# A change to a kernel

A Trainium2 kernel in raw Bass. Each change is traced through the code before it is run; then its result is given, and at the end why.

## The inputs

From the reference program:

~~~python
kernel_name = 'mk_gnn_preln_d4_gnn_r32_426ea2'
~~~

The reference program's inputs, by name, type and shape:

~~~text
x: float32 [3125, 128]
src: int32 [50000]
dst: int32 [50000]
edge_attr_64: float32 [50000, 64]
L0_gnn_W: float32 [128, 128]
L0_gnn_b: float32 [128]
L0_gnn_gamma: float32 [128]
L0_gnn_beta: float32 [128]
L1_gnn_Wq: float32 [128, 128]
L1_gnn_bq: float32 [128]
L1_gnn_Wk: float32 [128, 128]
L1_gnn_bk: float32 [128]
L1_gnn_Wv: float32 [128, 128]
L1_gnn_bv: float32 [128]
L1_gnn_We: float32 [64, 128]
L1_gnn_Wskip: float32 [128, 128]
L1_gnn_bskip: float32 [128]
L1_gnn_g1: float32 [128]
L1_gnn_b1: float32 [128]
L1_gnn_g2: float32 [128]
L1_gnn_b2: float32 [128]
L1_gnn_Wf1: float32 [128, 512]
L1_gnn_bf1: float32 [512]
L1_gnn_Wf2: float32 [512, 128]
L1_gnn_bf2: float32 [128]
L2_gnn_fc1_w: float32 [384, 128]
L2_gnn_attn_l1: float32 [3, 128]
L2_gnn_attn_r1: float32 [3, 128]
L2_gnn_res1_w: float32 [384, 128]
L2_gnn_bias1: float32 [3, 128]
L2_gnn_fc2_w: float32 [128, 384]
L2_gnn_attn_l2: float32 [1, 128]
L2_gnn_attn_r2: float32 [1, 128]
L2_gnn_res2_w: float32 [128, 384]
L2_gnn_bias2: float32 [1, 128]
L3_gnn_Wl0: float32 [128, 128]
L3_gnn_Wr0: float32 [128, 128]
L3_gnn_b0: float32 [128]
L3_gnn_g0: float32 [128]
L3_gnn_be0: float32 [128]
L3_gnn_rm0: float32 [128]
L3_gnn_rv0: float32 [128]
L3_gnn_Wl1: float32 [128, 128]
L3_gnn_Wr1: float32 [128, 128]
L3_gnn_b1: float32 [128]
L3_gnn_g1: float32 [128]
L3_gnn_be1: float32 [128]
L3_gnn_rm1: float32 [128]
L3_gnn_rv1: float32 [128]
~~~

## The kernel

This version passes the check below. Parts that the changes do not touch are left out, as marked.

~~~python
from contextlib import ExitStack
import concourse.bass as bass
import numpy as np
from concourse import mybir
F32 = mybir.dt.float32
BF16 = mybir.dt.bfloat16
I32 = mybir.dt.int32
ALU = mybir.AluOpType
ACT = mybir.ActivationFunctionType
AX_X = mybir.AxisListType.X
P = 128
N, E, D, ED = 3125, 50000, 128, 64
NT = -(-N // P)
# ... lines 14 to 16 left out
GC = 4
NG = -(-E // (P * GC))
CH = NG * GC
EP = CH * P
QA = 4
CQ = CH // QA
# ... lines 23 to 27 left out
BANK = 512
UNROLL = 4
PASSES = ("gcn", "attn", "gat1", "gat2", "sage1", "sage2")
WEIGHTED = {"attn": (H1, C1, 0.25), "gat1": (H2, D, 1.0), "gat2": (1, D, 1.0)}
# ... lines 32 to 37 left out
        self.base = {p: NG * i for i, p in enumerate(passes)}
    def at(self, p, q, r, back=0):
        return self.base[p] + 4 * q + (r - back + 1)
class RingSignal:
    def __init__(self, sems, passes, dmas=1):
        self.sems, self.ring, self.each = sems, len(sems), 16 * dmas
        self.base, self.total = {}, [0] * len(sems)
# ... lines 45 to 50 left out
    def at(self, p, q, r, before=0):
        use = q * (UNROLL // self.ring) + (r // self.ring + 1 - before)
        return use * self.each + self.base[p][r % self.ring]
# ... lines 54 to 56 left out
    def __init__(self, names, base, turns=1):
        assert len(set(names)) == len(names), names
        self.base, self.n = base, len(names)
        self.index = {name: i for i, name in enumerate(names)}
        self.end = base + turns * self.n
    def at(self, name, turn=0):
        return self.base + self.index[name] + turn * self.n
# ... lines 64 to 74 left out
def gnn_stack_kernel(nc, out, x, src, dst, edge_attr_64, **w):
    ctx = ExitStack()
    with ctx:
        def sb(name, shape, dt=F32):
            return ctx.enter_context(nc.sbuf_tensor(name, shape, dt))
        def sem(name):
            return ctx.enter_context(nc.semaphore(name))
        def hbm(name, shape, dt=F32):
            return nc.dram_tensor(name, shape, dt, kind="Internal").ap()
        esrc = hbm("esrc", [EP], I32)
        edst = hbm("edst", [P + EP], I32)
        attr_given = hbm("attr_given", [EP, ED])
        eattr = hbm("eattr", [EP, ED])
        breaks = hbm("breaks", [EP + P])
# ... lines 89 to 96 left out
        ends = {p: hbm(f"ends_{p}", [EP + P, width(p)]) for p in PASSES}
        carry = {p: hbm(f"carry_{p}", [CH + P, width(p)]) for p in PASSES}
        ident = sb("ident", [P, P])
        ones = sb("ones", [P, P])
        upper = sb("upper", [P, P])
        iota_row = sb("iota_row", [P, P])
        iota_i = sb("iota_i", [P, P], I32)
        dst_f = sb("dst_f", [P, CH])
# ... lines 105 to 110 stand in the diff
        carries = sb("carries", [CQ, QA, CH])
        spread = sb("spread", [H1, H1, CQ])
        deg = sb("deg", [P, 2, NT])
        norm = sb("norm", [P, 2, NT])
        cnt_r = sb("cnt_r", [P, NT])
        tot = sb("tot", [P, NT])
# ... lines 117 to 123 stand in the diff
        pad_i = sb("pad_i", [P, 4], I32)
        def row_of(key, n=D):
            return sb("r_" + key, [P, n])
# ... lines 127 to 174 left out
        first_rows = carve(agg, {"first": (CQ, (QA, D), F32)})["first"]
# ... lines 176 to 182 left out
        src_r, dst_r, prev_r, src_rf, dst_rf, brk_r = (prep[k] for k in ("src_r", "dst_r", "prev_r", "src_rf", "dst_rf", "brk_r"))
        after, after_i, part_i, lo_f, hi_f = (prep[k] for k in ("after", "after_i", "part_i", "lo_f", "hi_f"))
# ... lines 185 to 197 left out
        last_m = sb("last_m", [H1, CH])
        last_c = sb("last_c", [CQ, QA, H1])
# ... lines 200 to 214 left out
        gw = edge_part(CQ, QA, CH)
        z_rows = edge_part(CQ, QA, H2 * (D + 1))
        r_rows = edge_part(CQ, QA, H2 * (D + 1))
# ... lines 218 to 220 left out
        src_k, dst_k, dst_kf, rank = (by_block[k] for k in ("src_k", "dst_k", "dst_kf", "rank"))
        rank_i, pay, attr_k = (by_block[k] for k in ("rank_i", "pay", "attr_k"))
        by_node = carve(scratch, {k: (P, (NP,), F32) for k in ("nodes", "held", "run")})
        nodes, held, run = (by_node[k] for k in ("nodes", "held", "run"))
        ps = ctx.enter_context(nc.psum_tensor("ps", [P, 8 * BANK], F32))
# ... lines 226 to 232 left out
        s_steps = sem("s_steps")
# ... lines 234 to 237 left out
        starts_in = RingSignal([sem(f"starts_in{i}") for i in range(4)], ("attn",))
        attr_in = RingSignal([sem(f"attr_in{i}") for i in range(4)], ("attn",))
# ... lines 240 to 246 left out
        attr_t_done = GroupSignal(sem("attr_t_done"), ("attn",))
        attr_sb_done = GroupSignal(sem("attr_sb_done"), ("attn",))
        e_done = GroupSignal(sem("e_done"), ("attn",))
        kve_done = GroupSignal(sem("kve_done"), ("attn",))
# ... lines 251 to 260 left out
        same_f_done = GroupSignal(sem("same_f_done"), wp)
        sum_done = GroupSignal(sem("sum_done"), PASSES)
# ... lines 263 to 269 stand in the diff
        s_agg = sem("s_agg")
        chains = {}
        total = [0]
        def chain(key, names, turns=1):
            chains[key] = Steps(names, total[0], turns)
            total[0] = chains[key].end
        wt = [f"wt{i}" for i in range(16)]
        chain("prep", ["consts", "pads", "pads_out", "edges_in", "look_lt", "look_sum", "look_ps", "look_i",
# ... lines 278 to 286 stand in the diff
        for p in PASSES:
            heads = [[f"{s}{h}" for s in ("fb", "d")] + [f"e{h}", f"g{h}", f"r{h}"]
                     for h in range(WEIGHTED[p][0])] if p in WEIGHTED else [["r"]]
            pre = ["lc_ps", "lc_sb"] if p in WEIGHTED else []
            if p in WEIGHTED:
                chain("s_" + p, ["starts", "firsts"] + (["er_in", "er_ps", "er_sb"] if p != "attn" else []))
# ... lines 293 to 323 left out
        def _(sp):
            loads = [0]
            def load(dst_ap, src_ap):
                sp.dma_start(dst_ap, src_ap).then_inc(s_load, 16)
                loads[0] += 16
# ... lines 329 to 357 left out
            full = N // P * P
# ... lines 359 to 361 left out
            load(esrc[0:E].rearrange("(a n) -> a n", a=16), src.rearrange("(a n) -> a n", a=16))
            load(edst[P:P + E].rearrange("(a n) -> a n", a=16), dst.rearrange("(a n) -> a n", a=16))
            sp.wait_ge(s_steps, c.at("pads_out"))
            load(edst[0:P].rearrange("(p a) -> p a", a=1), pad_i[:, 0:1])
            npad = EP - E
            for d_ap, o in ((esrc, 0), (edst, P)):
# ... lines 368 to 388 stand in the diff
            stored = [0]
            def stores(cc, j, pairs):
# ... lines 391 to 402 left out
            split = tab_b[:, :, :, :].rearrange("p k s c -> p k (s c)")
            table_loop("n0", lambda j: [(node_rows(row_tab["gcn"], j), split)])
# ... lines 405 to 426 stand in the diff
                            sp.wait_ge(max_done.sem, max_done.at(p, q, r, 4))
                        g = q * UNROLL + r
                        v = breaks[bass.ds(g * (GC * P), GC * P + 1)]
# ... lines 430 to 465 left out
                else:
                    over_groups(sp, [(0, load_group), (4 if p == "attn" else 5, store_ends)])
# ... lines 468 to 479 stand in the diff
            table_loop("n_gcn", lambda j: [(node_rows(q_tab, j), tab[:, :, 0:D]),
                                           (node_rows(row_tab["attn"], j), tab[:, :, D:3 * D])])
            edge_pass("attn")
# ... lines 483 to 492 left out
            sp.wait_ge(s_steps, chains["n_sage2"].end)
# ... lines 494 to 497 left out
        def _(pool):
# ... lines 499 to 503 left out
            g.memset(zrow[:, :], 0.0)
# ... lines 505 to 507 left out
            g.memset(pad_i[:, 0:1], -1)
            g.memset(pad_i[:, 1:2], NP - 1)
# ... lines 510 to 516 stand in the diff
            g.affine_select(out=upper[:, :], in_=upper[:, :], compare_op=ALU.is_ge, fill=0.0, base=0,
                            pattern=[[1, P]], channel_multiplier=-1).then_inc(s_steps, 1)
            pool.wait_ge(s_steps, c.at("sort_in"))
            unsorted_pool = pool.value_load(unsorted_i[0:1, 0:1], min_val=0, max_val=EP)
            with pool.If(unsorted_pool > 0):
                pool.wait_ge(s_fill, FILLS)
                full = E // P * P
                pool.dma_start(attr_given[0:E, :], edge_attr_64).then_inc(s_sort_dma, 16)
                pool.dma_start(attr_given[E:E + P, :], zrow[:, 0:ED]).then_inc(s_sort_dma, 16)
                pool.dma_start(attr_given[E + P:EP, :], zrow[0:EP - E - P, 0:ED]).then_inc(s_sort_dma, 16)
                pool.dma_start(src_k[:, :], esrc.rearrange("(p i) -> p i", p=P)).then_inc(s_sort_dma, 16)
                pool.dma_start(dst_k[:, :], edst[P:P + EP].rearrange("(p i) -> p i", p=P)).then_inc(s_sort_dma, 16)
                g.iota(run[:, :].bitcast(I32), pattern=[[1, NP]], base=0, channel_multiplier=0).then_inc(s_sort_pool, 1)
                pool.wait_ge(s_sort_pool, 1)
                pool.wait_ge(s_sort_dma, 5 * 16)
            pool.sem_inc(s_steps, 1)
            pool.wait_ge(s_steps, c.at("sort_move"))
            with pool.If(unsorted_pool > 0):
                v_given = attr_given.rearrange("(p i g) c -> i p g c", p=P, g=GC)
                with pool.Fori(0, NG) as i:
# ... lines 537 to 539 left out
                    g.tensor_copy(pay[:, 2:5, :], rank_i[:, :, edges]).then_inc(s_sort_pool, 1)
                    pool.dma_start(attr_k[:, :, :], v_given[bass.ds(i, 1)].rearrange("i p g c -> (i p) g c"))\
                        .then_inc(s_sort_dma, 16)
                    pool.wait_ge(s_sort_pool, i + 2)
                    pool.wait_ge(s_sort_dma, i * (16 * (3 * GC + 1)) + 6 * 16)
                    apart(pool, s_apart_pool)
                    for k in range(GC):
                        for to, which, what in ((esrc.rearrange("(e a) -> e a", a=1), 2, pay[:, 0, k:k + 1]),
                                                (edst.rearrange("(e a) -> e a", a=1), 3, pay[:, 1, k:k + 1]),
                                                (eattr, 4, attr_k[:, k, :])):
                            g.indirect_dma_start(out=to, in_=what, in_offset=None, out_offset=bass.IndirectOffsetOnAxis(
# ... lines 551 to 560 stand in the diff
            gathered = [0]
            def edge_pass(p):
                W = width(p)
                weighted = p in WEIGHTED
                dst_tab = q_tab if p == "attn" else er_tab.get(p)
                dst_all = q_all if p == "attn" else er_all.get(p)
                def gather(q, r):
# ... lines 568 to 576 left out
                    for k in range(GC):
# ... lines 578 to 582 left out
                        g.indirect_dma_start(out=o, out_offset=None, in_=row_tab[p],
                                             in_offset=bass.IndirectOffsetOnAxis(ap=src_i[:, n:n + 1], axis=0))\
                         .then_inc(rows_in.of(r), 16)
                before = chains["n0"].end if p == "gcn" else chains["n_" + PASSES[PASSES.index(p) - 1]].end
# ... lines 587 to 595 stand in the diff
                                             in_offset=bass.IndirectOffsetOnAxis(ap=first_i[:, a:a + 1], axis=0))\
                         .then_inc(s_gather, 16)
                    gathered[0] += 16 * (NT + QA)
# ... lines 599 to 603 left out
                pool.wait_ge(s_steps, c.base + 1)
# ... lines 605 to 612 left out
                for t in range(NT):
                    g.indirect_dma_start(out=av[:, t, :], out_offset=None, in_=carry[p],
                                         in_offset=bass.IndirectOffsetOnAxis(ap=carry_i[:, t:t + 1], axis=0),
                                         compute_op=ALU.add).then_inc(s_gather, 16)
# ... lines 617 to 622 left out
        def _(act):
# ... lines 624 to 627 left out
            act.wait_ge(s_steps, chains["prep"].at("sort_in"))
            for t, parts in ((starts["attn"], 7), (starts["gat1"], 1), (starts["gat2"], 1)):
                n = EP * t.shape[1] // P // parts
# ... lines 631 to 642 stand in the diff
            def wt_copy():
                copy(fc1_t[:, :, :], ps[:, 0:384].rearrange("p (h n) -> p h n", h=3))
                copy(res1_t[:, :, :], bank(1)[:, 0:384].rearrange("p (h n) -> p h n", h=3))
# ... lines 646 to 654 left out
            def ln_act(c, j, pre):
                act.wait_ge(s_steps, c.at(pre + "sq", j))
                a.activation(sq[:, :, :], y[:, :, :], ACT.Square).then_inc(s_steps, 1)
                act.wait_ge(s_steps, c.at(pre + "sd", j))
# ... lines 659 to 677 left out
            act.wait_ge(s_fill, FILLS)
            def edge_pass(p):
                W = width(p)
# ... lines 681 to 694 left out
                def exps(q, r):
                    heads, _, scale = WEIGHTED[p]
# ... lines 697 to 718 left out
                if p in er_all:
# ... lines 720 to 722 left out
                    copy(er_c[:, :, 0:n].rearrange("p t c -> p c t"),
                         ps[:, 0:n * BANK].rearrange("p (c t) -> p c t", c=n)[:, :, 0:CH]).then_inc(s_steps, 1)
# ... lines 725 to 732 left out
                if weighted:
                    heads, _, scale = WEIGHTED[p]
                    act.wait_ge(s_steps, c.at("lc_sb"))
                    copy(last_c[:, :, 0:heads],
                                                        ps[0:CQ, 0:QA * heads].rearrange("p (a h) -> p a h", a=QA)).then_inc(s_steps, 1)
# ... lines 738 to 744 stand in the diff
            def t_copy(c, j, name, o, s):
                act.wait_ge(s_steps, c.at(name, j))
# ... lines 747 to 809 left out
        def _(pe):
            mm = nc.tensor.matmul
            c = chains["prep"]
            pe.wait_ge(s_steps, c.at("look_ps"))
            mm(ps[0:1, 0:1], falls[:, :], ones[0:CQ, 0:1], start=True, stop=True).then_inc(s_steps, 1)
            pe.wait_ge(s_steps, c.at("sort_pre"))
            unsorted_pe = pe.value_load(unsorted_i[0:1, 0:1], min_val=0, max_val=EP)
            for step, mat in (("sort_pre", upper), ("sort_tot", ones)):
                pe.wait_ge(s_steps, c.at(step))
                with pe.If(unsorted_pe > 0):
                    for n0 in range(0, NP, BANK):
                        n1 = min(n0 + BANK, NP)
                        mm(ps[:, n0:n1], mat[:, :], held[:, n0:n1], start=True, stop=True)
                pe.drain()
# ... lines 824 to 831 stand in the diff
                for s in range(2):
                    for k in range(UNROLL):
                        i = mm(ps[:, s * BANK:s * BANK + NT], hot_lo[:, 2 * slot + s, k, :], hot_hi[:, 2 * slot + s, k, :],
# ... lines 835 to 847 left out
            pe.wait_ge(s_steps, c.at("cum_ps"))
            mm(ps[:, 0:NT], upper[:, :], deg[:, 1, :], start=True, stop=True)
# ... lines 850 to 857 stand in the diff
            for i in range(16):
                mm(ps[:, (i // 3) * BANK + (i % 3) * D if i < 12 else 4 * BANK + (i - 12) * D:][:, 0:D],
                   raw[:, i, :], ident[:, :], start=True, stop=True)
# ... lines 861 to 866 left out
            def edge_pass(p):
                W = width(p)
# ... lines 869 to 871 left out
                if p in er_all:
                    cs = chains["s_" + p]
                    n = starts[p].shape[1]
# ... lines 875 to 881 stand in the diff
                def bcast_dst(q, r):
                    pe.wait_ge(diag_done.sem, diag_done.at(p, q, r))
                    if past(q, r, 1):
                        pe.wait_ge(same_done.sem, same_done.at(p, q, r, 1))
                    mm(bank(0), ones[:, :], diag[:, r % 2, :, :].rearrange("p k c -> p (k c)"), start=True, stop=True)\
# ... lines 887 to 970 left out
                else:
                    over_groups(pe, [(2, sums)])
# ... lines 973 to 986 stand in the diff
                        pe.wait_ge(s_steps, c.at(f"fb{h}"))
                        mm(ps[0:CQ, BANK:BANK + CH], spread[0:heads, h, :],
                                                          first_m[0:heads, :], start=True, stop=True).then_inc(s_steps, 1)
                        pe.wait_ge(s_steps, c.at(f"r{h}"))
                        carried(h, h * (cols + 1), (h + 1) * (cols + 1), gw).then_inc(s_steps, 1)
                else:
                    pe.wait_ge(s_steps, c.at("r"))
                    carried(0, 0, D, carries).then_inc(s_steps, 1)
# ... lines 995 to 1005 left out
            def part(t, k, n=P):
# ... lines 1007 to 1064 left out
        def _(dve):
            v = nc.vector
            tt, ts, stt = v.tensor_tensor, v.tensor_scalar, v.scalar_tensor_tensor
# ... lines 1068 to 1077 left out
            with dve.If(unsorted_dve > 0):
                v.memset(held[:, :], 0.0)
                v.tensor_copy(nodes[:, :], run[:, :].bitcast(I32))
                v.tensor_copy(dst_kf[:, :], dst_k[:, :]).then_inc(s_sort_dve, 1)
                dve.wait_ge(s_sort_dve, 1)
                with dve.Fori(0, CH) as i:
                    stt(held[:, :], nodes[:, :], dst_kf[:, bass.ds(i, 1)], held[:, :], ALU.is_equal, ALU.add)\
                        .then_inc(s_sort_dve, 1)
                    dve.wait_ge(s_sort_dve, i + 2)
# ... lines 1087 to 1089 left out
            with dve.If(unsorted_dve > 0):
                tt(run[:, :], ps[:, 0:NP], held[:, :], ALU.subtract).then_inc(s_sort_dve, 1)
                dve.wait_ge(s_sort_dve, CH + 2)
            dve.sem_inc(s_steps, 1)
            dve.wait_ge(s_steps, c.at("sort_rank"))
            with dve.If(unsorted_dve > 0):
                v.tensor_tensor_scan(held[:, :], bc(ones[:, 0:1], [P, NP]), ps[:, 0:NP], 0.0, ALU.mult, ALU.add)\
                    .then_inc(s_sort_dve, 1)
                dve.wait_ge(s_sort_dve, CH + 3)
                tt(held[:, :], held[:, :], ps[:, 0:NP], ALU.subtract).then_inc(s_sort_dve, 1)
                dve.wait_ge(s_sort_dve, CH + 4)
                tt(run[:, :], run[:, :], held[:, :], ALU.add).then_inc(s_sort_dve, 1)
                dve.wait_ge(s_sort_dve, CH + 5)
                with dve.Fori(0, CH) as i:
                    stt(held[:, :], nodes[:, :], dst_kf[:, bass.ds(i, 1)], run[:, :], ALU.is_equal, ALU.mult)\
                        .then_inc(s_sort_dve, 1)
                    dve.wait_ge(s_sort_dve, i * 2 + (CH + 6))
                    apart(dve, s_apart_dve)
                    v.reduce_sum(rank[:, bass.ds(i, 1)], held[:, :], axis=AX_X)
                    stt(run[:, :], nodes[:, :], dst_kf[:, bass.ds(i, 1)], run[:, :], ALU.is_equal, ALU.add)\
                        .then_inc(s_sort_dve, 1)
                    dve.wait_ge(s_sort_dve, i * 2 + (CH + 7))
                    apart(dve, s_apart_dve)
# ... lines 1113 to 1120 stand in the diff
            dve.wait_ge(s_steps, c.at("cast"))
            v.tensor_copy(src_rf[:, :, ::-1], src_r[:, :, :])
            v.tensor_copy(dst_rf[:, :, ::-1], dst_r[:, :, :]).then_inc(s_steps, 1)
            dve.wait_ge(s_steps, c.at("brk"))
            tt(brk_r[:, :, :], dst_r[:, :, :], prev_r[:, :, :], ALU.not_equal).then_inc(s_steps, 1)
            dve.wait_ge(s_steps, c.at("brk2"))
            ts(brk_r[:, :, :], brk_r[:, :, :], -BIG, None, ALU.mult).then_inc(s_steps, 1)
# ... lines 1128 to 1130 left out
            v.tensor_copy(dst_i[:, :], ps[:, BANK:BANK + CH]).then_inc(s_steps, 1)
            dve.wait_ge(s_steps, c.at("bits"))
            for i, t in enumerate((src_i, dst_i)):
                ts(part_i[:, :], t[:, :], P - 1, None, ALU.bitwise_and).then_inc(s_seed, 1)
# ... lines 1135 to 1137 left out
                ts(part_i[:, :], t[:, :], 7, None, ALU.logical_shift_right).then_inc(s_seed, 1)
# ... lines 1139 to 1154 left out
            dve.wait_ge(s_steps, chains["prep"].end)
# ... lines 1156 to 1163 left out
            v.tensor_copy(deg[:, 1, :], ps[:, BANK:BANK + NT]).then_inc(s_steps, 1)
            n = lambda i: ntmp[:, i, :]
            ni = lambda i: ntmp_i[:, i, :]
            dve.wait_ge(s_steps, c.at("deg_max"))
            ts(norm[:, :, :], deg[:, :, :], 1.0, None, ALU.max).then_inc(s_steps, 1)
# ... lines 1169 to 1171 left out
            ts(n(0), deg[:, 1, :], 1.0, None, ALU.max).then_inc(s_seed, 1)
# ... lines 1173 to 1175 left out
            v.tensor_copy(tot[:, :], ps[:, BANK:BANK + NT]).then_inc(s_steps, 1)
            dve.wait_ge(s_steps, c.at("tot_scan"))
            v.tensor_tensor_scan(tot_x[:, :], ones[:, 0:NT], tot[:, :], 0.0, ALU.mult, ALU.add).then_inc(s_steps, 1)
            dve.wait_ge(s_steps, c.at("tot_ex"))
            tt(tot_x[:, :], tot_x[:, :], tot[:, :], ALU.subtract).then_inc(s_steps, 1)
            dve.wait_ge(s_steps, c.at("cum"))
            tt(cum[:, :], tot_x[:, :], ps[:, 0:NT], ALU.add).then_inc(s_steps, 1)
            dve.wait_ge(s_steps, c.at("nz"))
            ts(n(0), deg[:, 1, :], 0.0, None, ALU.is_gt).then_inc(s_steps, 1)
            dve.wait_ge(s_steps, c.at("end"))
            stt(n(1), cum[:, :], -1.0, n(0), ALU.add, ALU.mult).then_inc(s_steps, 1)
            dve.wait_ge(s_steps, c.at("end_ii"))
# ... lines 1188 to 1195 stand in the diff
            ts(end_i[:, :], n(2), float(EP), None, ALU.add).then_inc(s_steps, 1)
            dve.wait_ge(s_steps, c.at("blk_i"))
            ts(ni(2), ni(0), 7, None, ALU.logical_shift_right).then_inc(s_steps, 1)
            dve.wait_ge(s_steps, c.at("blk_f"))
            v.tensor_copy(n(3), ni(2)).then_inc(s_steps, 1)
            dve.wait_ge(s_steps, c.at("start"))
            tt(n(4), cum[:, :], deg[:, 1, :], ALU.subtract).then_inc(s_steps, 1)
            dve.wait_ge(s_steps, c.at("inner"))
            stt(n(4), n(3), float(P), n(4), ALU.mult, ALU.is_ge).then_inc(s_steps, 1)
            dve.wait_ge(s_steps, c.at("blk_m"))
            tt(n(4), n(4), n(0), ALU.mult).then_inc(s_steps, 1)
            dve.wait_ge(s_steps, c.at("blk_n"))
            stt(n(3), n(3), float(-CH), n(4), ALU.add, ALU.mult).then_inc(s_steps, 1)
            dve.wait_ge(s_steps, c.at("carry_i"))
            ts(carry_i[:, :], n(3), float(CH), None, ALU.add).then_inc(s_steps, 1)
            dve.wait_ge(s_steps, c.at("st_i"))
            tt(n(5), cum[:, :], deg[:, 1, :], ALU.subtract).then_inc(s_steps, 1)
            dve.wait_ge(s_steps, c.at("st_x"))
            v.tensor_copy(ni(3), n(5)).then_inc(s_steps, 1)
            dve.wait_ge(s_steps, c.at("st_f"))
            ts(ni(4), ni(3), P - 1, None, ALU.bitwise_xor).then_inc(s_steps, 1)
            dve.wait_ge(s_steps, c.at("id_f"))
            v.tensor_copy(n(6), node_i[:, :])
            v.tensor_copy(n(7), ni(4)).then_inc(s_steps, 1)
            dve.wait_ge(s_steps, c.at("st_d"))
            ts(n(6), n(6), float(EP), None, ALU.add).then_inc(s_steps, 1)
            dve.wait_ge(s_steps, c.at("st_m"))
            tt(n(7), n(7), n(6), ALU.subtract).then_inc(s_steps, 1)
            dve.wait_ge(s_steps, c.at("st_n"))
# ... lines 1225 to 1230 stand in the diff
            dve.wait_ge(s_steps, c.at("after_f"))
# ... lines 1232 to 1238 stand in the diff
                i = stt(carries[:, a, :], ps[0:CQ, BANK:BANK + CH], last_dst[:, a:a + 1], carries[:, a, :],
                        ALU.is_equal, ALU.mult)
            i.then_inc(s_steps, 1)
            dve.wait_ge(s_steps, c.at("spread"))
            v.tensor_copy(
                spread[:, :, :], bc(ident[0:H1, 0:H1].rearrange("h (g c) -> h g c", c=1), [H1, H1, CQ])).then_inc(s_steps, 1)
# ... lines 1245 to 1262 left out
            def norm_steps(c, j, pre):
                dve.wait_ge(s_steps, c.at(pre + "mean", j))
                v.reduce_sum(st[:, 0, :], Y, axis=AX_X).then_inc(s_steps, 1)
                dve.wait_ge(s_steps, c.at(pre + "neg", j))
                ts(st[:, 4, :], st[:, 0, :], 1.0 / D, None, ALU.mult).then_inc(s_steps, 1)
                dve.wait_ge(s_steps, c.at(pre + "cent", j))
                tt(Y, Y, nb(st[:, 4, :]), ALU.subtract).then_inc(s_steps, 1)
                dve.wait_ge(s_steps, c.at(pre + "var", j))
                v.reduce_sum(st[:, 0, :], sq[:, :, :], axis=AX_X).then_inc(s_steps, 1)
                dve.wait_ge(s_steps, c.at(pre + "vare", j))
                ts(st[:, 1, :], st[:, 0, :], 1.0 / D, EPS, ALU.mult, ALU.add).then_inc(s_steps, 1)
                dve.wait_ge(s_steps, c.at(pre + "rs", j))
# ... lines 1275 to 1302 left out
            def edge_pass(p):
                W = width(p)
# ... lines 1305 to 1358 left out
                def maxima(q, r):
# ... lines 1360 to 1375 left out
                    v.tensor_tensor_scan(mx[0:heads, s, :], b[:, GC * P:0:-1], fwd[0:heads, s, ::-1],
                                         -BIG, ALU.add, ALU.max).then_inc(max_done.sem, 1)
                def difs(q, r):
# ... lines 1379 to 1382 left out
                    tt(dif[:, r % 2, 0:n], logit[:, r % 2, 0:n], max_ps(p)[:, 0:n], ALU.subtract).then_inc(dif_done.sem, 1)
# ... lines 1384 to 1406 left out
                c = chains["x_" + p]
                if weighted:
# ... lines 1409 to 1420 stand in the diff
            av = agg_of("gcn")
            for j in range(NJ):
                dve.wait_ge(s_steps, c.at("an", j))
                tt(a_n[:, :, 0:D], tiles(av, j), nb(cols(norm[:, 1, :], j)), ALU.mult).then_inc(s_steps, 1)
                lin = ps[:, 8 * P:13 * P].rearrange("p (k c) -> p k c", k=JT)
                dve.wait_ge(s_steps, c.at("y", j))
                tt(Y, lin, fb(rows["L0_gnn_b"][:, :]), ALU.add).then_inc(s_steps, 1)
                norm_steps(c, j, "a")
                dve.wait_ge(s_steps, c.at("an2", j))
                tt(Y, Y, nb(st[:, 3, :]), ALU.mult).then_inc(s_steps, 1)
                dve.wait_ge(s_steps, c.at("ag", j))
                tt(Y, Y, fb(rows["L0_gnn_gamma"][:, :]), ALU.mult).then_inc(s_steps, 1)
                dve.wait_ge(s_steps, c.at("ab", j))
                tt(Y, Y, fb(rows["L0_gnn_beta"][:, :]), ALU.add).then_inc(s_steps, 1)
                dve.wait_ge(s_steps, c.at("ar", j))
                stt(Y, Y, 0.0, tiles(h_sb, j), ALU.max, ALU.add).then_inc(s_steps, 1)
# ... lines 1437 to 1441 left out
                tt(tab[:, :, :], q_v, fb(b_qkv[:, :], 3 * D), ALU.add).then_inc(s_steps, 1)
            def weights_of(c, j, p):
# ... lines 1444 to 1449 left out
                ts(r0, a[:, :, :, nc_:nc_ + 1], 0.5, None, ALU.max).then_inc(s_steps, 1)
# ... lines 1451 to 1454 left out
                tt(o, a[:, :, :, 0:nc_], bc(r1, [P, JT, heads, nc_]), ALU.mult).then_inc(s_steps, 1)
# ... lines 1456 to 1557 left out
~~~

## The check

Each version is built for the chip and then run in the instruction-level simulator with its race detector on. The run must end, and the outputs must be finite and agree with the reference within bounds. A version can fail by a data race, a semaphore race, a deadlock, NaN or inf, wrong values, a read of memory that it has not written, or a refusal by the build. The simulator fills memory that was never written with NaN and refuses most reads of bytes that still belong to an earlier tile.

## Change 1, to the kernel above

~~~diff
--- before.py
+++ after.py
@@ -105,6 +105,7 @@
         src_i = sb("src_i", [P, CH], I32)
         dst_i = sb("dst_i", [P, CH], I32)
         start_i = sb("start_i", [P, NT], I32)
+        start_q_i = sb("start_q_i", [P, NT], I32)
         node_i = sb("node_i", [P, NT], I32)
         first_i = sb("first_i", [CQ, QA], I32)
         last_dst = sb("last_dst", [CQ, QA])
@@ -117,7 +118,7 @@
         tot_x = sb("tot_x", [P, NT])
         cum = sb("cum", [P, NT])
         ntmp = sb("ntmp", [P, 9, NT])
-        ntmp_i = sb("ntmp_i", [P, 5, NT], I32)
+        ntmp_i = sb("ntmp_i", [P, 8, NT], I32)
         end_i = sb("end_i", [P, NT], I32)
         carry_i = sb("carry_i", [P, NT], I32)
         zrow = sb("zrow", [P, 390])
@@ -263,7 +264,7 @@
         evac_done = GroupSignal(sem("evac_done"), PASSES)
         dst_done = GroupSignal(sem("dst_done"), wp)
         s_fill = sem("s_fill")
-        FILLS = 16 * (7 + 1 + 1 + 2)
+        FILLS = 16 * (7 + 1 + 1 + GC + 2)
         s_sort_dve, s_sort_pool, s_sort_dma = sem("s_sort_dve"), sem("s_sort_pool"), sem("s_sort_dma")
         s_seed = sem("s_seed")
         s_gather = sem("s_gather")
@@ -278,9 +279,9 @@
                        "sort_in", "sort_hist", "sort_pre", "sort_pre_sb", "sort_tot", "sort_rank", "sort_move", "iota_f", "cast", "brk", "brk2",
                        "cols", "cols_i", "bits", "bits_f"])
         chain("hist", ["hist_start", "hist_read", "deg_max", "deg_sqrt", "deg_norm", "cnt_r", "cum_ps", "tot_sb", "tot_scan",
-                       "tot_ex", "cum", "nz", "end", "end_ii", "end_xor", "end_f", "end_m", "end_i",
+                       "tot_ex", "cum", "nz", "end", "end_ii", "end_xor", "end_r1", "end_r2", "end_r3", "end_r4", "end_r5", "end_f", "end_m", "end_i",
                        "blk_i", "blk_f", "start", "inner", "blk_m", "blk_n", "carry_i",
-                       "st_i", "st_x", "st_f", "id_f", "st_d", "st_m", "st_n", "start_i",
+                       "st_i", "st_x", "st_f", "id_f", "st_d", "st_m", "st_n", "start_i", "sq_r1", "sq_r2", "sq_r3", "sq_r4", "sq_r5", "sq_f", "sq_d", "sq_n", "start_q",
                        "bnd_ps", "last_sb", "after_f", "carries", "carries2", "spread",
                        "wt_ps", "wt_sb", "bn_var", "bn_sd", "bn_rs", "bn_a", "bn_b1", "bn_b2", "bn_b3", "brk_out"])
         chain("n0", ["xl"] + ln("a") + ["hs", "hkeep", "hn", "hi", "r1", "mid", "r2", "lo", "store"], NJ)
@@ -368,21 +369,22 @@
                 load(d_ap[o + E:o + E + P].rearrange("(p a) -> p a", a=1), pad_i[:, 1:2])
                 load(d_ap[o + E + P:o + EP].rearrange("(p a) -> p a", a=1), pad_i[0:npad - P, 1:2])
             tail = E % P
-            load(eattr[E - tail:E - tail + P - tail, :], zrow[0:P - tail, 0:ED])
-            load(eattr[EP - P:EP, :], zrow[:, 0:ED])
+            at_end = eattr[EP - GC * P:EP, :].rearrange("(p k) c -> k p c", k=GC)
+            load(at_end[2][0:P - tail, :], zrow[0:P - tail, 0:ED])
+            load(at_end[3], zrow[:, 0:ED])
             for p in PASSES:
                 load(ends[p][EP:EP + P, :], zrow[:, 0:width(p)])
                 load(carry[p][CH:CH + P, :], zrow[:, 0:width(p)])
             landed()
             sp.sem_inc(s_steps, 1)
             sp.wait_ge(s_steps, c.at("edges_in"))
-            load(src_r[:, :, :], esrc.rearrange("(a t e) -> t a e", a=QA, e=P))
-            load(dst_r[:, :, :], edst[P:P + EP].rearrange("(a t e) -> t a e", a=QA, e=P))
-            load(prev_r[:, :, :], edst[P - 1:P - 1 + EP].rearrange("(a t e) -> t a e", a=QA, e=P))
+            load(src_r[:, :, :], esrc.rearrange("(t a e) -> t a e", a=QA, e=P))
+            load(dst_r[:, :, :], edst[P:P + EP].rearrange("(t a e) -> t a e", a=QA, e=P))
+            load(prev_r[:, :, :], edst[P - 1:P - 1 + EP].rearrange("(t a e) -> t a e", a=QA, e=P))
             landed()
             sp.sem_inc(s_steps, 1)
             sp.wait_ge(s_steps, chains["hist"].at("brk_out"))
-            load(breaks[0:EP].rearrange("(a t e) -> t a e", a=QA, e=P), brk_r[:, :, :])
+            load(breaks[0:EP].rearrange("(t a e) -> t a e", a=QA, e=P), brk_r[:, :, :])
             load(breaks[EP:EP + P].rearrange("(p a) -> p a", a=1), ntmp[:, 8, 0:1])
             landed()
             sp.sem_inc(s_steps, 1)
@@ -405,22 +407,25 @@
             def edge_pass(p):
                 c = chains["x_" + p]
                 W = width(p)
-                v_out = ends[p][0:EP, :].rearrange("(g k p) c -> g p k c", k=GC, p=P)
-                v_attr = eattr.rearrange("(g k p) c -> g p k c", k=GC, p=P)
+                v_out = ends[p][0:EP, :].rearrange("(g p k) c -> g p k c", k=GC, p=P)
+                v_attr = eattr.rearrange("(g p k) c -> g p k c", k=GC, p=P)
                 if p in WEIGHTED:
                     cs = chains["s_" + p]
                     sp.wait_ge(s_steps, cs.at("firsts"))
-                    load(starts[p][0:EP, :].rearrange("(a t e) c -> t a e c", a=QA, e=P)[:, :, P - 1, :],
-                         first_rows[:, :, 0:starts[p].shape[1]])
+                    if p == "attn":
+                        v = starts[p][0:EP, :].rearrange("(t e a) c -> t a e c", a=QA, e=P)
+                    else:
+                        v = starts[p][0:EP, :].rearrange("(t a e) c -> t a e c", a=QA, e=P)
+                    load(v[:, :, P - 1, :], first_rows[:, :, 0:starts[p].shape[1]])
                     landed()
                     sp.sem_inc(s_steps, 1)
                     if p != "attn":
                         sp.wait_ge(s_steps, cs.at("er_in"))
                         load(er_r[:, :, 0:P * starts[p].shape[1]],
-                             starts[p][0:EP, :].rearrange("(a t e) c -> t a (e c)", a=QA, e=P))
+                             starts[p][0:EP, :].rearrange("(t a e) c -> t a (e c)", a=QA, e=P))
                         landed()
                         sp.sem_inc(s_steps, 1)
-                v_st = starts["attn"][0:EP, :].rearrange("(g k p) c -> g p k c", k=GC, p=P)
+                v_st = starts["attn"][0:EP, :].rearrange("(g p k) c -> g p k c", k=GC, p=P)
                 def load_group(q, r):
                     if p in WEIGHTED:
                         if past(q, r, 4):
@@ -468,12 +473,12 @@
                 for r in range(2):
                     sp.wait_ge(ends_out.of((NG - 1 - r) % 4), ends_out.at(p, (NG - 1 - r) // 4, (NG - 1 - r) % 4))
                 sp.wait_ge(s_steps, c.at("z_in"))
-                v = ends[p][0:EP, :].rearrange("(a t e) c -> t a e c", a=QA, e=P)
+                v = ends[p][0:EP, :].rearrange("(t e a) c -> t a e c", a=QA, e=P)
                 load(z_rows[:, :, 0:W], v[:, :, 0, :])
                 landed()
                 sp.sem_inc(s_steps, 1)
                 sp.wait_ge(s_steps, c.at("r_out"))
-                load(carry[p][0:CH, :].rearrange("(a t) c -> t a c", a=QA), r_rows[:, :, 0:W])
+                load(carry[p][0:CH, :].rearrange("(t a) c -> t a c", a=QA), r_rows[:, :, 0:W])
                 landed()
                 sp.sem_inc(s_steps, 1)
             edge_pass("gcn")
@@ -510,7 +515,7 @@
             g.memset(scratch[:, :], 0.0).then_inc(s_setup, 1)
             g.iota(node_i[:, :], pattern=[[P, NT]], base=0, channel_multiplier=1)
             g.iota(iota_i[:, :], pattern=[[1, P]], base=0, channel_multiplier=0)
-            g.iota(after_i[:, :], pattern=[[1, CH]], base=0, channel_multiplier=-1).then_inc(s_steps, 1)
+            g.iota(after_i[:, :], pattern=[[1, CH]], base=0, channel_multiplier=-QA).then_inc(s_steps, 1)
             pool.wait_ge(s_steps, c.at("pads"))
             g.affine_select(out=ident[:, :], in_=ident[:, :], compare_op=ALU.not_equal, fill=1.0, base=0,
                             pattern=[[-1, P]], channel_multiplier=1)
@@ -551,10 +556,10 @@
                                 ap=pay[:, which, k:k + 1], axis=0)).then_inc(s_sort_dma, 16)
                     pool.wait_ge(s_sort_dma, i * (16 * (3 * GC + 1)) + 16 * (6 + 3 * GC))
                     apart(pool, s_apart_pool)
-                pool.dma_start(src_r[:, :, :], esrc.rearrange("(a t e) -> t a e", a=QA, e=P)).then_inc(s_sort_dma, 16)
-                pool.dma_start(dst_r[:, :, :], edst[P:P + EP].rearrange("(a t e) -> t a e", a=QA, e=P))\
+                pool.dma_start(src_r[:, :, :], esrc.rearrange("(t a e) -> t a e", a=QA, e=P)).then_inc(s_sort_dma, 16)
+                pool.dma_start(dst_r[:, :, :], edst[P:P + EP].rearrange("(t a e) -> t a e", a=QA, e=P))\
                     .then_inc(s_sort_dma, 16)
-                pool.dma_start(prev_r[:, :, :], edst[P - 1:P - 1 + EP].rearrange("(a t e) -> t a e", a=QA, e=P))\
+                pool.dma_start(prev_r[:, :, :], edst[P - 1:P - 1 + EP].rearrange("(t a e) -> t a e", a=QA, e=P))\
                     .then_inc(s_sort_dma, 16)
                 pool.wait_ge(s_sort_dma, 16 * (5 + NG * (3 * GC + 1) + 3))
             pool.sem_inc(s_steps, 1)
@@ -587,9 +592,10 @@
                 pool.wait_ge(s_steps, before)
                 if weighted:
                     c2 = dst_tab.shape[1]
+                    at = start_q_i if p == "attn" else start_i
                     for t in range(NT):
                         g.indirect_dma_start(out=starts[p], in_=dst_all[:, t, :], in_offset=None,
-                                             out_offset=bass.IndirectOffsetOnAxis(ap=start_i[:, t:t + 1], axis=0))\
+                                             out_offset=bass.IndirectOffsetOnAxis(ap=at[:, t:t + 1], axis=0))\
                          .then_inc(s_gather, 16)
                     for a in range(QA):
                         g.indirect_dma_start(out=first_rows[:, a, 0:c2], out_offset=None, in_=dst_tab,
@@ -631,12 +637,16 @@
                 flat = t[0:EP, :].rearrange("(b p e) c -> b p (e c)", b=parts, p=P)
                 for b in range(parts):
                     act.dma_start(flat[b], scratch[:, 0:n]).then_inc(s_fill, 16)
-            full = E // P * P
-            tail = E - full
-            act.dma_start(eattr[0:full, :].rearrange("(t p) c -> t p c", p=P),
-                          edge_attr_64[0:full, :].rearrange("(t p) c -> t p c", p=P)[:, ::-1, :]).then_inc(s_fill, 16)
-            act.dma_start(eattr[full + P - tail:full + P, :].rearrange("t (s c) -> s t c", s=2),
-                          edge_attr_64[full:E, :].rearrange("t (s c) -> s t c", s=2)[:, ::-1, :]).then_inc(s_fill, 16)
+            full = E // (GC * P) * (GC * P)
+            tail = E % P
+            for k in range(GC):
+                act.dma_start(eattr[0:full, :].rearrange("(g p k) c -> k p g c", p=P, k=GC)[k],
+                              edge_attr_64[0:full, :].rearrange("(g k p) c -> k p g c", p=P, k=GC)[k][::-1, :, :])\
+                    .then_inc(s_fill, 16)
+            at_end = eattr[full:EP, :].rearrange("(p k) c -> p k c", k=GC)
+            act.dma_start(at_end[:, 0:2, :], edge_attr_64[full:full + 2 * P, :]
+                          .rearrange("(k p) c -> p k c", p=P)[::-1, :, :]).then_inc(s_fill, 16)
+            act.dma_start(at_end[P - tail:P, 2, :], edge_attr_64[E - tail:E, :][::-1, :]).then_inc(s_fill, 16)
             c = chains["hist"]
             act.wait_ge(s_steps, c.at("deg_sqrt"))
             a.activation(norm[:, :, :], norm[:, :, :], ACT.Sqrt).then_inc(s_steps, 1)
@@ -738,7 +748,7 @@
                     for h in range(heads):
                         act.wait_ge(s_steps, c.at(f"e{h}"))
                         for t in range(QA):
-                            i = a.activation(gw[:, t, t * CQ:], gw[:, t, t * CQ:], ACT.Exp, scale=-scale)
+                            i = a.activation(gw[:, t, :], gw[:, t, :], ACT.Exp, scale=-scale)
                         i.then_inc(s_steps, 1)
                 act.wait_ge(s_steps, c.at("r_sb"))
                 copy(r_rows[:, :, 0:W], r_v).then_inc(s_steps, 1)
@@ -824,8 +834,8 @@
                 pe.sem_inc(s_steps, 1)
             pe.wait_ge(s_steps, c.at("cols"))
             for a in range(QA):
-                mm(ps[:, a * CQ:(a + 1) * CQ], src_rf[:, a, :], ident[0:CQ, 0:CQ], start=True, stop=True)
-                i = mm(ps[:, BANK + a * CQ:BANK + (a + 1) * CQ], dst_rf[:, a, :], ident[0:CQ, 0:CQ], start=True, stop=True)
+                mm(ps[:, a:CH:QA], src_rf[:, a, :], ident[0:CQ, 0:CQ], start=True, stop=True)
+                i = mm(ps[:, BANK + a:BANK + CH:QA], dst_rf[:, a, :], ident[0:CQ, 0:CQ], start=True, stop=True)
             i.then_inc(s_steps, 1)
             def hist(first, last, turn, slot):
                 pe.wait_ge(s_hot, turn * 2 + 2)
@@ -850,8 +860,8 @@
             mm(ps[:, BANK:BANK + NT], ones[:, :], deg[:, 1, :], start=True, stop=True).then_inc(s_steps, 1)
             pe.wait_ge(s_steps, c.at("bnd_ps"))
             for a in range(QA):
-                mm(ps[0:CQ, a:a + 1], dst_f[:, a * CQ:(a + 1) * CQ], ident[:, 0:1], start=True, stop=True)
-                mm(ps[0:CQ, QA + a:QA + a + 1], dst_f[:, a * CQ:(a + 1) * CQ], ident[:, P - 1:P], start=True, stop=True)
+                mm(ps[0:CQ, a:a + 1], dst_f[:, a::QA], ident[:, 0:1], start=True, stop=True)
+                mm(ps[0:CQ, QA + a:QA + a + 1], dst_f[:, a::QA], ident[:, P - 1:P], start=True, stop=True)
             mm(ps[0:CQ, BANK:BANK + CH], bc(ident[:, P - 1:P], [P, CQ]), dst_f[:, :], start=True, stop=True)\
                 .then_inc(s_steps, 1)
             pe.wait_ge(s_steps, c.at("wt_ps"))
@@ -875,7 +885,7 @@
                     pe.wait_ge(s_steps, cs.at("er_ps"))
                     for a in range(QA):
                         for h in range(n):
-                            i = nc.tensor.transpose(ps[:, h * BANK + a * CQ:h * BANK + (a + 1) * CQ],
+                            i = nc.tensor.transpose(ps[:, h * BANK + a:h * BANK + CH:QA],
                                                     er_r[:, a, h:P * n:n], ident[0:CQ, 0:CQ])
                     i.then_inc(s_steps, 1)
                     pe.wait_ge(s_steps, cs.end)
@@ -973,14 +983,14 @@
                 c = chains["x_" + p]
                 def carried(h, c0, c1, mat):
                     for b in range(QA):
-                        for t in range(b + 1):
-                            i = mm(ps[0:CQ, (4 + b) * BANK + c0:(4 + b) * BANK + c1], mat[:, t, b * CQ:(b + 1) * CQ],
-                                   z_rows[:, t, c0:c1], start=t == 0, stop=t == b)
+                        for t in range(QA):
+                            i = mm(ps[0:CQ, (4 + b) * BANK + c0:(4 + b) * BANK + c1], mat[:, t, b::QA],
+                                   z_rows[:, t, c0:c1], start=t == 0, stop=t == QA - 1)
                     return i
                 if weighted:
                     pe.wait_ge(s_steps, c.at("lc_ps"))
                     for a in range(QA):
-                        i = mm(ps[0:CQ, a * heads:(a + 1) * heads], last_m[0:heads, a * CQ:(a + 1) * CQ],
+                        i = mm(ps[0:CQ, a * heads:(a + 1) * heads], last_m[0:heads, a::QA],
                                ident[0:heads, 0:heads], start=True, stop=True)
                     i.then_inc(s_steps, 1)
                     for h in range(heads):
@@ -1113,8 +1123,18 @@
                 v.tensor_copy(rank_i[:, 0, :], rank[:, :])
                 ts(rank_i[:, 1, :], rank[:, :], float(P), None, ALU.add).then_inc(s_sort_dve, 1)
                 dve.wait_ge(s_sort_dve, 3 * CH + 6)
-                ts(rank_i[:, 2, :], rank_i[:, 0, :], P - 1, None, ALU.bitwise_xor).then_inc(s_sort_dve, 1)
+                x_i, b_i, row_i = dst_kf[:, :].bitcast(I32), rank[:, :].bitcast(I32), rank_i[:, 2, :]
+                ts(x_i, rank_i[:, 0, :], P - 1, None, ALU.bitwise_xor).then_inc(s_sort_dve, 1)
                 dve.wait_ge(s_sort_dve, 3 * CH + 7)
+                ts(row_i, x_i, 9, 9, ALU.logical_shift_right, ALU.logical_shift_left)
+                ts(b_i, x_i, P - 1, 2, ALU.bitwise_and, ALU.logical_shift_left).then_inc(s_sort_dve, 1)
+                dve.wait_ge(s_sort_dve, 3 * CH + 8)
+                tt(row_i, row_i, b_i, ALU.bitwise_or).then_inc(s_sort_dve, 1)
+                dve.wait_ge(s_sort_dve, 3 * CH + 9)
+                ts(b_i, x_i, 7, GC - 1, ALU.logical_shift_right, ALU.bitwise_and).then_inc(s_sort_dve, 1)
+                dve.wait_ge(s_sort_dve, 3 * CH + 10)
+                tt(row_i, row_i, b_i, ALU.bitwise_or).then_inc(s_sort_dve, 1)
+                dve.wait_ge(s_sort_dve, 3 * CH + 11)
             dve.sem_inc(s_steps, 1)
             dve.wait_ge(s_steps, c.at("iota_f"))
             v.tensor_copy(iota_row[:, :], iota_i[:, :]).then_inc(s_steps, 1)
@@ -1188,8 +1208,20 @@
             v.tensor_copy(ni(0), n(1)).then_inc(s_steps, 1)
             dve.wait_ge(s_steps, c.at("end_xor"))
             ts(ni(1), ni(0), P - 1, None, ALU.bitwise_xor).then_inc(s_steps, 1)
+            def edge_rows(pre, x, row, part):
+                dve.wait_ge(s_steps, c.at(pre + "1"))
+                ts(row, x, 9, 9, ALU.logical_shift_right, ALU.logical_shift_left).then_inc(s_steps, 1)
+                dve.wait_ge(s_steps, c.at(pre + "2"))
+                ts(part, x, P - 1, 2, ALU.bitwise_and, ALU.logical_shift_left).then_inc(s_steps, 1)
+                dve.wait_ge(s_steps, c.at(pre + "3"))
+                tt(row, row, part, ALU.bitwise_or).then_inc(s_steps, 1)
+                dve.wait_ge(s_steps, c.at(pre + "4"))
+                ts(part, x, 7, GC - 1, ALU.logical_shift_right, ALU.bitwise_and).then_inc(s_steps, 1)
+                dve.wait_ge(s_steps, c.at(pre + "5"))
+                tt(row, row, part, ALU.bitwise_or).then_inc(s_steps, 1)
+            edge_rows("end_r", ni(1), ni(5), ni(6))
             dve.wait_ge(s_steps, c.at("end_f"))
-            v.tensor_copy(n(2), ni(1)).then_inc(s_steps, 1)
+            v.tensor_copy(n(2), ni(5)).then_inc(s_steps, 1)
             dve.wait_ge(s_steps, c.at("end_m"))
             stt(n(2), n(2), float(-EP), n(0), ALU.add, ALU.mult).then_inc(s_steps, 1)
             dve.wait_ge(s_steps, c.at("end_i"))
@@ -1225,6 +1257,15 @@
             tt(n(7), n(7), n(0), ALU.mult).then_inc(s_steps, 1)
             dve.wait_ge(s_steps, c.at("start_i"))
             tt(start_i[:, :], n(7), n(6), ALU.add).then_inc(s_steps, 1)
+            edge_rows("sq_r", ni(4), ni(7), ni(6))
+            dve.wait_ge(s_steps, c.at("sq_f"))
+            v.tensor_copy(n(7), ni(7)).then_inc(s_steps, 1)
+            dve.wait_ge(s_steps, c.at("sq_d"))
+            tt(n(7), n(7), n(6), ALU.subtract).then_inc(s_steps, 1)
+            dve.wait_ge(s_steps, c.at("sq_n"))
+            tt(n(7), n(7), n(0), ALU.mult).then_inc(s_steps, 1)
+            dve.wait_ge(s_steps, c.at("start_q"))
+            tt(start_q_i[:, :], n(7), n(6), ALU.add).then_inc(s_steps, 1)
             dve.wait_ge(s_steps, c.at("last_sb"))
             v.tensor_copy(first_i[:, :], ps[0:CQ, QA:2 * QA])
             v.tensor_copy(last_dst[:, :], ps[0:CQ, 0:QA]).then_inc(s_steps, 1)
@@ -1232,7 +1273,7 @@
             v.tensor_copy(after[:, :], after_i[0:CQ, :]).then_inc(s_steps, 1)
             dve.wait_ge(s_steps, c.at("carries"))
             for a in range(QA):
-                i = ts(carries[:, a, :], after[:, :], float(a * CQ), None, ALU.is_gt)
+                i = ts(carries[:, a, :], after[:, :], float(a), None, ALU.is_gt)
             i.then_inc(s_steps, 1)
             dve.wait_ge(s_steps, c.at("carries2"))
             for a in range(QA):
@@ -1409,12 +1450,12 @@
                     for h in range(heads):
                         dve.wait_ge(s_steps, c.at(f"d{h}"))
                         for t in range(QA):
-                            i = ts(gw[:, t, t * CQ:], ps[0:CQ, BANK + t * CQ:BANK + CH], last_c[:, t, h:h + 1], 0.0,
+                            i = ts(gw[:, t, :], ps[0:CQ, BANK:BANK + CH], last_c[:, t, h:h + 1], 0.0,
                                    ALU.subtract, ALU.max)
                         i.then_inc(s_steps, 1)
                         dve.wait_ge(s_steps, c.at(f"g{h}"))
                         for t in range(QA):
-                            i = tt(gw[:, t, t * CQ:], gw[:, t, t * CQ:], carries[:, t, t * CQ:], ALU.mult)
+                            i = tt(gw[:, t, :], gw[:, t, :], carries[:, t, :], ALU.mult)
                         i.then_inc(s_steps, 1)
             edge_pass("gcn")
             c = chains["n_gcn"]
~~~

### Trace

1. The diff, in its order.
- `start_q_i` [P, NT] I32 is new; `ntmp_i` grows from 5 to 8 slots.
- `FILLS` gains GC; chain "hist" gains `end_r1..5`, `sq_r1..5`, `sq_f`, `sq_d`, `sq_n`, `start_q` on `s_steps`.
- SP: zero pads of `eattr`; `src_r`, `dst_r`, `prev_r`, `breaks` become "(t a e)".
- SP edge pass: `v_out`, `v_attr`, `v_st` become "(g p k)"; first rows, `er_r`, z rows and `carry` are re-indexed.
- Pool: `after_i` multiplier -QA; sort reloads; the scatter index is `start_q_i` for attn.
- ACT: `eattr` fill by k; exp over whole `gw`.
- PE: strided PSUM outputs and stationary operands; `carried` sums over all t.
- DVE: the sort path's row index, worked out with `dst_kf` and `rank` bytes as scratch; `edge_rows`; `carries` threshold; full-width `gw`.

2. Constants. NG = ceil(50000/512) = 98, CH = 392, EP = 50176, CQ = 98, NT = 25, NP = 3200. E mod 128 = 80; `full` = 97*512 = 49664, leaving 336 = 2*128 + 80 edges. SBUF growth is 100 + 300 bytes per partition; the total cannot be formed, and the growth is small.

3. Block numbering. Old `src_r[t, a, e]` was edge (a*98+t)*128+e; the new one is (4t+a)*128+e. The transposing matmul writes `ps[:, a:CH:QA]`: for a=0 columns 0,4..388, for a=3 columns 3..391, each 98 wide, matching `ident[0:CQ, 0:CQ]`. Column 4t+a is block 4t+a, so `src_i` and `dst_i` keep their natural numbering. Does the next `start=True` in the same bank destroy earlier columns? By the Trainium skill's PSUM page, `first_mm` clears bits and not data, and no column accumulates here. `breaks` is written by the same "(t a e)" map, so `breaks[g*512 : +513]` still reads natural order. `prev_r` uses the same map shifted by one edge.

4. `eattr` pads. `at_end` begins at 49664. Block k=2 holds edges 49920..49999, so e=0..79, placed reversed at p=127..48. SP zeros p=0..47 of k=2 and all of k=3. ACT writes k=0,1 for all p from edges 49664..49919, and `at_end[P - tail:P, 2, :]`, p=48..127, from the 80 last edges reversed: p=48 receives e=79. The exact rows are disjoint and every row is covered. The four `k` DMAs write rows g*512+4p+k, disjoint by residue k. Is this a race? They interleave in address range but share no byte.

5. Shapes of those DMAs: destination "(g p k) c -> k p g c"[k] is [128, 97, 64]; the source is the same shape with a leading step reversed. Each run is 64 elements, 12416 runs per DMA, 776 for each of 16 engines, far below 65,535. The reversed dimension is now first, where the old lines reversed dim 1 (the old tail even split c by `s=2`). Does a leading negative step pass the builder? Both sides are DRAM, so there is no partition rule; the Trainium skill does not speak of a leading negative DMA step. This remains a residual doubt only.

6. `FILLS`: 7+1+1 zero fills, GC=4 k copies, 2 tail copies = 15, times 16 = 240. The printed loops issue exactly 9 + 4 + 2 increments of 16. It closes. SP's `load` count remains self-counted, and the number of pad loads is unchanged at two.

7. "hist" steps. After `end_xor` increments, the value is that of `end_r1`; `edge_rows("end_r", ...)` waits and increments once for each of five names, then `end_f`. After `start_i` come five `sq_r`, then `sq_f`, `sq_d`, `sq_n`, `start_q`, one increment each, then `bnd_ps` on PE. Names are unique, and `c` is still the hist chain when the function is called. Each read-after-write on DVE has its wait.

8. Row arithmetic. x = n*128+e with n = 4g+k. (x>>9)<<9 = 512g; (x&127)<<2 = 4e; (x>>7)&3 = k. The row is 512g+4e+k, the "(g p k)" row. Example x=50175: g=97, k=3, e=127: 49664+508+3 = 50175, in range. Operand pairs are all bitwise or shift, on int32; `row` and `part` are distinct slots: ni(5)/ni(6), then ni(7)/ni(6). ni(6) is reused only after `end_r5` finished. `n(2)` now copies ni(5); the sentinel EP still arises through `n(0)`. For a node of degree zero, the garbage row is multiplied by zero.

9. `start_q`: n(7) copies ni(7); n(6) still holds node + EP from `st_d`; (n7-n6)*n0+n6 gives the row or the trash row. ni(4) is not overwritten between `st_f` and `sq_r4`. Pool reads `start_q_i` in attn only, after `chains["n_gcn"].end`, well past its write.

10. Sort path. `x_i` overwrites `dst_kf`, last read in the `Fori` ended by waits; `b_i` overwrites `rank` after the wait at 3*CH+7, past both `rank` readers (3*CH+6). Increments: xor gives +7; the pair, whose second op increments, gives +8; or gives +9; k gives +10; or gives +11. Every wait equals its count. `row_i` from the first of the pair lacks its own increment, but the second op's increment follows it in DVE's FIFO. `rank_i[:, 2, :]` is the index for `eattr` only, as `which` 4; indices 2 and 3 of `pay` stay natural.

11. Tables. attn's `starts` is scattered by `start_q_i`, read by `v_st` "(g p k)", and its first rows go to "(t e a)" with e=127: row 512t+508+a; since QA = GC, that is block 4t+a's first edge. gat1, gat2 and sage passes: weighted ones use `start_i`, "(t a e)" and `er_r` "(t a e)", and the transposes put a's columns at `h*BANK + a` step 4, so `er_c` reads natural order. fp32 transposes are outside the Trainium skill's warning on narrow transposes with stepped outputs.

12. `ends` is stored by `v_out` and gathered through `end_i`, both "(g p k)". z rows take "(t e a)" at e=0, row 512t+a, the last edge of block 4t+a. `dst_f[:, a::QA]` gives `last_dst[t, a]` and `first_i[t, a]` for block 4t+a.

13. Carries. `after` = n-4t; `is_gt` a means n > 4t+a, strictly later blocks. Any t may now feed any b, and the loop runs all four t with start at 0 and stop at 3, in banks 4..7. `mat[:, t, b::QA]` is 98 columns, output row t' is block 4t'+b, and `carry` "(t a)" stores it so; `carry_i` is the natural block number. Example: block 5 (t=1,a=1) to 6 (t'=1,b=2): n-4t = 2 > 1, included. Could the old triangular `gw` leave unwritten bytes now read? `d{h}` writes `gw[:, t, :]` whole from `ps[0:CQ, BANK:BANK + CH]`, before exp and before `g{h}`. The max with 0 keeps exp at or below one, so no inf times zero arises. `last_c` uses `last_m[0:heads, a::QA]`, matching t and a.

14. Weighing. No count, row or ordering fault is found. The riskiest new accesses are the interleaved, leading-reversed `eattr` copies; their disjoint rows and the line `FILLS = 16 * (7 + 1 + 1 + GC + 2)` close them, save for builder treatment of the reversed leading step. The unprinted loads of `v_attr` and `v_st` keep the same tile shape. The forecast is a pass.

Verdict before the run: it passes the check (chance of passing: 82 in 100).

### Result

The version was refused by the build.

~~~text
ValueError: I-14463: neuron-cc cannot compile the DMA traced at kernel.py:643. Its source access pattern on in_edge_attr_64 is [[-64, 128], [32768, 97], [1, 64]] ([step, count] in elements, after Bass reshaped it to match the other side), starting at element 8128. Dim 0 has a step of -64, and only a later dim may step backwards through DRAM. Issue one DMA for each step of dim 0, or copy in forward order and reorder afterwards (a matmul with a flipped identity reverses the partitions of finite values).
  line 1598, in kernel: return _run(nc, [arrays], core_ids=[0]).results[0]["out_x"]
~~~

## Trying a fix

Step 5 left this as a doubt; the message makes it a refusal. Its source pattern on `in_edge_attr_64` is [[-64, 128], [32768, 97], [1, 64]]: 128 edges backwards, 97 groups 4*128*64 apart, one row of 64. Start 8128 is 127*64, so k = 0. The change put p first and reversed it with `[k][::-1, :, :]`, where the old line kept t first. The same slip stands in both tail copies: `[::-1, :, :]` over p and `[::-1, :]` over 80 rows; the old tail's `s=2` split supplied a forward first dimension. A repair must give all three a forward dim 0 and keep each element's destination. Putting g or k first does that for two, and splitting c does it for the last. No copy is added, so `FILLS` stays.

~~~diff
--- before.py
+++ after.py
@@ -641,11 +641,12 @@
             tail = E % P
             for k in range(GC):
-                act.dma_start(eattr[0:full, :].rearrange("(g p k) c -> k p g c", p=P, k=GC)[k],
-                              edge_attr_64[0:full, :].rearrange("(g k p) c -> k p g c", p=P, k=GC)[k][::-1, :, :])\
+                act.dma_start(eattr[0:full, :].rearrange("(g p k) c -> k g p c", p=P, k=GC)[k],
+                              edge_attr_64[0:full, :].rearrange("(g k p) c -> k g p c", p=P, k=GC)[k][:, ::-1, :])\
                     .then_inc(s_fill, 16)
-            at_end = eattr[full:EP, :].rearrange("(p k) c -> p k c", k=GC)
-            act.dma_start(at_end[:, 0:2, :], edge_attr_64[full:full + 2 * P, :]
-                          .rearrange("(k p) c -> p k c", p=P)[::-1, :, :]).then_inc(s_fill, 16)
-            act.dma_start(at_end[P - tail:P, 2, :], edge_attr_64[E - tail:E, :][::-1, :]).then_inc(s_fill, 16)
+            at_end = eattr[full:EP, :].rearrange("(p k) c -> k p c", k=GC)
+            act.dma_start(at_end[0:2], edge_attr_64[full:full + 2 * P, :]
+                          .rearrange("(k p) c -> k p c", p=P)[:, ::-1, :]).then_inc(s_fill, 16)
+            act.dma_start(at_end[2][P - tail:P, :].rearrange("t (s c) -> s t c", s=2),
+                          edge_attr_64[E - tail:E, :].rearrange("t (s c) -> s t c", s=2)[:, ::-1, :]).then_inc(s_fill, 16)
             c = chains["hist"]
             act.wait_ge(s_steps, c.at("deg_sqrt"))
~~~

The sources become [[32768, 97], [-64, 128], [1, 64]], [[8192, 2], [-64, 128], [1, 64]] and [[32, 2], [-64, 80], [1, 32]], each with a forward dim 0. Destinations keep the same rows, and 4 + 2 increments still match `FILLS`. The prime 97 outermost may put 12416 runs on one engine, below 65,535. The remaining risk is a second fault that the refusal hid, in the re-indexed tables or strided matmuls; none is seen. Chance of passing: 84 in 100.

The patched version passed the check.

The patched version passes, so the build accepts all three kinds of copy and the outputs agree; it was not run on a chip. The patch cures the fault for the check and adds no wait. It gives up spread: by the Trainium skill's DMA page, 97 outermost leaves a `k` copy on one engine, and 2 outermost leaves each tail copy on at most two. No run tested the tail hunk alone.

## Why change 1 failed

The deciding rule comes from the message: a DMA pattern may not step backwards through DRAM in dim 0; a later dim may. Before the change, t in front of the full tiles and the `s=2` split in front of the tail kept the reversed dimension out of dim 0. The build stopped at the first copy, so the refusal of the other `k` copies and of the two tail copies follows from the rule and was not seen.

On a chip. The build refuses this version, so no program exists and nothing reaches a chip.

The trace in hindsight. Step 5 went wrong. It saw the fault's form, "The reversed dimension is now first, where the old lines reversed dim 1", and asked whether the builder accepts it, then closed on "Both sides are DRAM, so there is no partition rule", keeping it as "residual doubt only". Absence of a partition rule says nothing about the sign of a step. Step 14 repeated the exception and still forecast a pass.

The removed lines gave the hint: the old tail used `"t (s c) -> s t c", s=2`, a split with no use for the data except to put a dimension in front of the reversed one. Step 5 noticed that split and did not ask what it was for.

Recounted, step 4's row ranges, step 6's 15 * 16 = 240 and step 10's counts to 3 * CH + 11 hold, and the patched version keeps them. Step 5's 12416 runs per copy hold too; its 776 per engine belongs to the form with p outermost, which the build refused. The refusal rests on none of these. The trace named no second fault, and the pass of the patched version shows none.

To carry over. When a change rewrites a DRAM copy that reads rows backwards, write out the access pattern and check that the negative step is not in dim 0. An odd-looking split in the old copy, such as `s=2` in front of the reversed dimension, may be there for that rule.
